# A change to a kernel

A Trainium2 kernel in raw Bass. Each change is traced through the code before it is run; then its result is given, and at the end why.

## The inputs

From the reference program:

~~~python
kernel_name = 'mk_hybrid_d2_jaxref_r8_0e72be'
~~~

The reference program's inputs, by name, type and shape:

~~~text
L0_attn_a_query: float32 [2, 1024, 256]
L0_attn_a_w_q: float32 [256, 2048]
L0_attn_a_b_q: float32 [2048]
L0_attn_a_w_k: float32 [256, 2048]
L0_attn_a_b_k: float32 [2048]
L0_attn_a_w_v: float32 [256, 2048]
L0_attn_a_b_v: float32 [2048]
L0_attn_a_w_o: float32 [2048, 256]
L0_attn_a_b_o: float32 [256]
L0_attn_b_Wk: float32 [256, 256]
L0_attn_b_Wv: float32 [256, 256]
L0_attn_b_Wo: float32 [256, 256]
L0_attn_b_ln_gamma: float32 [256]
L0_attn_b_ln_beta: float32 [256]
L0_ffn_w_gate_up: float32 [2048, 256]
L0_ffn_w_proj: float32 [256, 1024]
L1_attn_a_Wq: float32 [256, 256]
L1_attn_a_Wk: float32 [64, 256]
L1_attn_a_Wv: float32 [64, 256]
L1_attn_a_Wo: float32 [256, 256]
L1_attn_b_Wq: float32 [2048, 256]
L1_attn_b_Wk: float32 [2048, 256]
L1_attn_b_Wv: float32 [2048, 256]
L1_attn_b_Wo: float32 [256, 2048]
L1_ffn_SU_ug: float32 [256]
L1_ffn_SU_dp: float32 [1024]
L1_ffn_Wscale_ug: float32 [2048]
L1_ffn_Wscale_dp: float32 [256]
L1_ffn_W_up: float32 [1024, 256]
L1_ffn_W_gate: float32 [1024, 256]
L1_ffn_W_down: float32 [256, 1024]
~~~

## The kernel

This version passes the check below. Parts that the changes do not touch are left out, as marked.

~~~python
from contextlib import ExitStack
import concourse.bass as bass
from concourse import mybir
F32 = mybir.dt.float32
F32R = mybir.dt.float32r
BF16 = mybir.dt.bfloat16
ALU = mybir.AluOpType
ACT = mybir.ActivationFunctionType
AX = mybir.AxisListType
P = 128
BATCH, SEQ, D = 2, 1024, 256
TOK = BATCH * SEQ
NT = TOK // P
QT = SEQ // P
# ... lines 15 to 31 left out
    def sb(self, name, shape, dt=F32):
        return self.ctx.enter_context(self.nc.sbuf_tensor(f"{self.name}_{name}", shape, dt))
    def ps(self, name, shape, dt=F32):
        return self.ctx.enter_context(self.nc.psum_tensor(f"{self.name}_{name}", shape, dt))
    def sem(self, name):
        self.sems.append(self.nc.alloc_semaphore(f"{self.name}_{name}"))
        return self.sems[-1]
    def clear(self):
        for sem in self.sems:
# ... lines 41 to 45 left out
def layer_norm(nc, name, src, dst, consts, gamma_beta=None):
    split = isinstance(dst, list)
# ... lines 48 to 58 left out
        low_done = s.sem("low")
        block = s.block()
# ... lines 61 to 103 left out
        def _(pe):
            for g in range(NG):
                if g >= 2:
                    pe.wait_ge(low_done if split else copy_done, (g - 1) * DC)
                pe.wait_ge(xn_done, g * GT + GT)
                for c in range(DC):
                    for j in range(GT):
                        mm = nc.tensor.transpose(turned[g % 2][c][:, j * P:(j + 1) * P],
                                                 xn[g % 2][:, j, c * P:(c + 1) * P], consts["ident"][:, :])
                mm.then_inc(turn_done, 1)
def causal_attention(nc, name, X, consts, pack, cap_dram, slopes=None, out_bias=None):
# ... lines 115 to 122 left out
    with Scope(nc, name) as s:
        raw = s.sb("raw", [P, RAW])
        wqk = [[s.sb(f"wqk{e}{p}", [P, 4 * DH], F32R) for p in "hl"] for e in range(2)]
        wv = [s.sb(f"wv{p}", [P, DC, 2 * DH], F32R) for p in "hl"]
        wo = [[s.sb(f"wo{i}{p}", [P, 2, D], F32R) for p in "hl"] for i in range(2)]
        bqk = [s.sb(f"bqk{i}", [P, 4]) for i in range(2)]
        XT = [s.sb(f"XT{p}", [P, DC, SEQ], F32R) for p in "hl"]
        q = [[s.sb(f"q{i}{p}", [P, SEQ], F32R) for p in "hl"] for i in range(2)]
        k = [[s.sb(f"k{i}{p}", [P, SEQ], F32R) for p in "hl"] for i in range(2)]
        V = [[s.sb(f"V{i}{p}", [P, QT, 2 * DH], F32R) for p in "hl"] for i in range(2)]
        prob = [s.sb(f"prob{i}", [P, (i + 5) * P]) for i in range(4)]
        pT = [[s.sb(f"pT{i}{p}", [P, 6 + 2 * i, 2 * P], F32R) for p in "hl"] for i in range(2)]
        aT = [[s.sb(f"aT{i}{p}", [P, 2 * P], F32R) for p in "hl"] for i in range(2)]
        part = [s.sb(f"part{i}", [P, 2, D]) for i in range(2)]
# ... lines 137 to 139 left out
        rinv = s.sb("rinv", [P, 2 * QT])
# ... lines 141 to 149 left out
            bvT = [s.sb(f"bvT{p}", [P, 2, P], F32R) for p in "hl"]
# ... lines 151 to 155 left out
        full, high_done, low_done, o_out = s.sem("full"), s.sem("high_done"), s.sem("low_done"), s.sem("o_out")
# ... lines 157 to 160 left out
        block = s.block()
# ... lines 162 to 216 left out
        QK = {e: slice(e * 4 * DH, (e + 1) * 4 * DH) for e in range(2)}
        WV = slice(8 * DH, 12 * DH)
# ... lines 219 to 223 left out
            def load(m):
                if m > 0:
                    sp.wait_ge(wl_done, w_no[m - 1, "o"])
                    if (m - 1, "bv") in w_no:
                        sp.wait_ge(wl_done, w_no[m - 1, "bv"])
                sp.dma_start(raw[:, :], pack[m % (HEADS // 2)]).then_inc(raw_in, 16)
# ... lines 230 to 594 left out
        raw_in, cast_done, mag_done, mean_done, step = (s.sem(x) for x in ("raw", "cast", "mag", "mean", "step"))
        sc_done, out_done, put_done = s.sem("sc"), s.sem("out"), s.sem("put")
        block = s.block()
        dflat = dst.rearrange("p c n -> p (c n)")
        @block.sync
        def _(sp):
            sp.dma_start(raw[:, :], w_dram).then_inc(raw_in, 16)
# ... lines 602 to 619 left out
        def _(pe):
            for i in range(n):
                pe.wait_ge(mag_done, i + 1)
                if i >= 2:
                    pe.wait_ge(sc_done, i - 1)
                nc.tensor.matmul(mean[i % 2][:, :], consts["group"][:, :], mag[:, i % 2, :],
                                 start=True, stop=True).then_inc(mean_done, 1)
# ... lines 627 to 650 left out
def swiglu(nc, name, X, XT, consts, w1, w2, rms, weights_in=None):
    H, L = 0, 1
    with Scope(nc, name) as s:
        GT = 4
        NG = NT // GT
        N = GT * P
        sil = [s.sb(f"sil{i}", [P, N]) for i in range(2)]
        hf = [s.sb(f"hf{i}", [P, N]) for i in range(2)]
        hT = [s.sb(f"hT{p}", [P, FC, N], F32R) for p in "hl"]
# ... lines 660 to 666 left out
        low_done = s.sem("low_done")
# ... lines 668 to 680 left out
        block = s.block()
        @block.tensor
        def _(pe):
# ... lines 684 to 696 left out
                    mm = nc.tensor.matmul(ssp[:, j:j + 1], sq[f % 2][:, j * P:(j + 1) * P], consts["ones"][:, 0:1],
                                          start=(f == 0 and j == 0), stop=(f == FC - 1), skip_group_check=True)
                mm.then_inc(ss_done, 1)
            with pe.Fori(0, NG) as g:
# ... lines 701 to 716 left out
                for i in range(2):
                    for j in range(2):
                        t = 2 * i + j
                        for f in range(FC):
# ... lines 721 to 726 left out
                            mm = product(yp[i][:, j * D:(j + 1) * D], terms, f == 0, f == FC - 1)
# ... lines 728 to 731 left out
        def _(act):
# ... lines 733 to 737 left out
            def high(g, f):
# ... lines 739 to 759 left out
            if rms:
                act.wait_ge(ss_out, NG + 1)
                nc.scalar.activation(std[:, :], ssq[:, :], ACT.Sqrt, bias=consts["eps"][:, 1:2],
                                     scale=1.0 / FF).then_inc(std_done, 1)
        @block.vector
        def _(dve):
            for sm in (h_done, low_done) + ((ss_out,) if rms else (y_out,)):
                dve.sem_inc(sm, 1)
            def low(g, f):
# ... lines 769 to 799 left out
def hadamard_weights(nc, name, consts, io, w1, w2):
    with Scope(nc, name) as s:
# ... lines 802 to 809 left out
        high_done, low_done, half_done = s.sem("high"), s.sem("low"), s.sem("half")
        acc = [s.ps(f"acc{i}", [P, NCOL]) for i in range(2)]
        w_in, dn_in, fold, mixed, done = (s.sem(x) for x in ("w_in", "dn_in", "fold", "mixed", "done"))
        block = s.block()
# ... lines 814 to 816 left out
        def _(sp):
            sp.dma_start(wdn[0][:, :, :], io["dn1"]).then_inc(dn_in, 16)
            sp.dma_start(wug[:, :, :], io["ug1"]).then_inc(w_in, 16)
            sp.dma_start(had[:, :, :], io["had"]).then_inc(w_in, 16)
            sp.dma_start(sc1[:, :], io["sc1"]).then_inc(w_in, 16)
            sp.dma_start(sc2[:, :], io["sc2"]).then_inc(w_in, 16)
            sp.dma_start(su[:, :], io["su"]).then_inc(w_in, 16)
        @block.tensor
        def _(pe):
            pe.wait_ge(w_in, 80)
            for k in range(n1 + n2):
                if k >= 2:
                    pe.wait_ge(done, k - 1)
                if k < n1:
                    ci, n = divmod(k, 2 * FF // NCOL)
                    for cj in range(DC):
                        mm = nc.tensor.matmul(acc[k % 2][:, :], had[:, ci & cj, :],
                                              wug[:, cj, n * NCOL:(n + 1) * NCOL],
                                              start=(cj == 0), stop=(cj == DC - 1))
                else:
# ... lines 837 to 839 left out
                    mm = nc.tensor.matmul(acc[k % 2][:, :], had[:, 2, :],
# ... lines 841 to 852 left out
        def _(dve):
            dve.wait_ge(w_in, 80)
            for k in range(n1 + n2):
# ... lines 856 to 864 left out
                else:
# ... lines 866 to 868 left out
                    nc.vector.scalar_tensor_tensor(out[:, D:2 * D], acc[k % 2][:, D:2 * D],
                                                   su[:, DC + c + 1:DC + c + 2], sc2[:, :],
                                                   ALU.mult, ALU.mult).then_inc(done, 1)
        def place(parts1, parts2, k):
            if k < n1:
                ci, n = divmod(k, 2 * FF // NCOL)
                return parts1[:, ci, n * NCOL:(n + 1) * NCOL]
            c = 2 * (k - n1)
            return parts2[:, c:c + 2, :].rearrange("p c n -> p (c n)")
        @block.scalar
        def _(act):
            for k in range(n1 + n2):
                act.wait_ge(done, k + 1)
                nc.scalar.activation(place(w1[0], w2[0], k), full[k % 2][:, :], ACT.Copy).then_inc(high_done, 1)
        @block.gpsimd
        def _(pool):
            fold_chunks(pool)
            for k in range(n1 + n2):
                pool.wait_ge(high_done, k + 1)
                nc.gpsimd.tensor_tensor(place(w1[1], w2[1], k), full[k % 2][:, :],
                                        place(w1[0], w2[0], k).bitcast(F32), ALU.subtract).then_inc(low_done, 1)
def rotary_features(nc, name, XT, jobs, table):
    with Scope(nc, name) as s:
        N = 512
        cs = s.sb("cs", [P, 2, SEQ])
        w_sb = []
        for k, (dst, w_dram, M, tiles) in enumerate(jobs):
# ... lines 896 to 901 left out
        block = s.block()
        work = [(k, m, n) for k, job in enumerate(jobs) for m in range(job[3]) for n in range(TOK // N)]
        @block.sync
        def _(sp):
            sp.dma_start(cs[:, :, :], table).then_inc(w_in, 16)
            for k, job in enumerate(jobs):
                sp.dma_start(w_sb[k][:, :, :, :], job[1]).then_inc(w_in, 16)
        @block.tensor
        def _(pe):
            pe.wait_ge(w_in, 16 * (1 + len(jobs)))
            for i, (k, m, n) in enumerate(work):
                M = jobs[k][2]
                if i >= 2:
                    pe.wait_ge(mul_done, 2 * (i - 1))
                for v, bank in enumerate((pa, pb)):
                    for c in range(DC):
                        mm = nc.tensor.matmul(bank[i % 2][0:M, :], w_sb[k][:, v, c, m * M:(m + 1) * M],
                                              XT[:, c, n * N:(n + 1) * N], start=(c == 0), stop=(c == DC - 1))
                mm.then_inc(pe_done, 1)
        @block.vector
        def _(dve):
            dve.wait_ge(w_in, 16 * (1 + len(jobs)))
            for i, (k, m, n) in enumerate(work):
                M, pos = jobs[k][2], n * N % SEQ
# ... lines 926 to 928 left out
                nc.vector.tensor_tensor(ta[i % 2][0:M, :], pa[i % 2][0:M, :], cs[0:M, 0, pos:pos + N],
                                        ALU.mult).then_inc(mul_done, 1)
                nc.vector.tensor_tensor(tb[i % 2][0:M, :], pb[i % 2][0:M, :], cs[0:M, 1, pos:pos + N],
                                        ALU.mult).then_inc(mul_done, 1)
        @block.gpsimd
        def _(pool):
            for i, (k, m, n) in enumerate(work):
                dst, M = jobs[k][0], jobs[k][2]
                pool.wait_ge(mul_done, 2 * (i + 1))
                nc.gpsimd.tensor_tensor(dst[0:M, m, n * N:(n + 1) * N], ta[i % 2][0:M, :], tb[i % 2][0:M, :],
                                        ALU.add).then_inc(add_done, 1)
def project_tokens(nc, name, XT, w_dram, width, put):
    with Scope(nc, name) as s:
# ... lines 942 to 944 left out
        block = s.block()
        @block.sync
        def _(sp):
            sp.dma_start(w[:, :, :], w_dram).then_inc(w_in, 16)
        @block.tensor
        def _(pe):
            pe.wait_ge(w_in, 16)
            for t in range(NT):
                if t >= 4:
                    pe.wait_ge(out_done, t - 3)
                for c in range(DC):
                    mm = nc.tensor.matmul(acc[t % 4][:, :], XT[:, c, t * P:(t + 1) * P], w[:, c, :],
                                          start=(c == 0), stop=(c == DC - 1))
                mm.then_inc(pe_done, 1)
        @block.vector
        def _(dve):
            for t in range(NT):
                dve.wait_ge(pe_done, t + 1)
                put(t, acc[t % 4]).then_inc(out_done, 1)
def turn(nc, name, src, dst, consts, to_features):
    with Scope(nc, name) as s:
        bank = [s.ps(f"bank{i}", [P, 4 * P]) for i in range(4)]
        pe_done, out_done = s.sem("pe"), s.sem("out")
        block = s.block()
        work = [(c, g) for g in range(NT // 4) for c in range(DC)]
# ... lines 970 to 974 left out
        def _(pe):
            for i, (c, g) in enumerate(work):
                if i >= 4:
                    pe.wait_ge(out_done, i - 3)
                for j in range(4):
                    t = 4 * g + j
                    mm = nc.tensor.transpose(bank[i % 4][:, j * P:(j + 1) * P],
                                             tok(src, c, t) if to_features else feat(src, c, t), consts["ident"][:, :])
                mm.then_inc(pe_done, 1)
        @block.scalar
        def _(act):
            for i, (c, g) in enumerate(work):
                act.wait_ge(pe_done, i + 1)
                if to_features:
                    out = dst[:, c, g * 4 * P:(g + 1) * 4 * P]
                    nc.scalar.activation(out, bank[i % 4][:, :], ACT.Copy).then_inc(out_done, 1)
# ... lines 991 to 1003 stand in the diff
        with Scope(nc, name + "p") as p:
            qf = p.sb("qf", [P, 2, TOK])
            kf = p.sb("kf", [P, 1, TOK])
            rotary_features(nc, name + "r", XT, [(qf, io["wq1"], P, 2), (kf, io["wk1"], 64, 1)], io["rope1"])
            with Scope(nc, name + "z") as z:
                zd = z.sem("zd")
                block = z.block()
                @block.gpsimd
                def _(pool):
                    nc.gpsimd.memset(Vx[:, :, :, HD:32], 0.0).then_inc(zd, 1)
                    pool.wait_ge(zd, 1)
                    nc.gpsimd.memset(Vx[:, :, :, HD:HD + 1], 1.0).then_inc(zd, 1)
            project_tokens(nc, name + "v", XT, io["wv1"], NKV * HD,
# ... lines 1017 to 1291 stand in the diff
def delta_rule(nc, name, X, XT, consts, io):
    C = 16
    NC = P // C
    NCH = BATCH * DC
    with Scope(nc, name) as o:
        kT = o.sb("kT", [P, DC, TOK])
        KV = o.sb("KV", [P, NT, DC, 2, P])
        rotary_features(nc, name + "r", XT, [(kT, io["wk0"], P, 2)], io["rope0"])
        project_tokens(nc, name + "v", XT, io["wv0"], D, lambda t, ps: nc.vector.tensor_copy(
            KV[:, t, :, 1, :], ps[:, :].rearrange("p (c n) -> p c n", n=P)))
        turn(nc, name + "k", kT, lambda c, g: KV[:, 4 * g:4 * g + 4, c, 0, :], consts, False)
        with Scope(nc, name + "m") as s:
            masks = s.sb("masks", [P, NC])
            hm = s.sb("hm", [P, 2, P])
            MK = [s.sb(f"MK{i}", [P, NC, P]) for i in range(2)]
# ... lines 1307 to 1309 left out
            U = [s.ps(f"U{q}", [P, 4 * P]) for q in range(NCH)]
            Z = [s.ps(f"Z{i}", [P, NCH, P]) for i in range(2)]
            PP = [s.ps(f"PP{i}", [P, 2, 2, P]) for i in range(2)]
# ... lines 1313 to 1326 left out
            def _(sp):
                sp.dma_start(masks[:, :], io["chunk"]).then_inc(m_in, 16)
                sp.dma_start(hm[:, :, :], io["hm"]).then_inc(m_in, 16)
            @block.scalar
            def _(act):
                act.sem_inc(z_out, 2)
                act.wait_ge(m_in, 32)
                def mask_k(t, q):
# ... lines 1335 to 1337 left out
                    for j in range(NC):
                        nc.scalar.activation(MK[q % 2][:, j, :],
                                             KV[:, bass.ds(t + b * QT, 1), c, 0, :].rearrange("p a n -> p (a n)"),
                                             ACT.Copy, scale=masks[:, j:j + 1]).then_inc(mk_done, 1)
# ... lines 1342 to 1371 left out
            def _(pe):
                def product(t, p):
# ... lines 1374 to 1378 left out
                    for e in range(2):
                        mm = nc.tensor.matmul(PP[p % 2][:, e, :, :], MK[q % 2][:, 2 * pair + e, :],
                                              KV[:, bass.ds(t + b * QT, 1), c, :, :].rearrange("p a v n -> p (a v n)"),
                                              start=True, stop=True)
                    mm.then_inc(pp_done, 1)
# ... lines 1384 to 1408 left out
            def _(dve):
                dve.wait_ge(m_in, 32)
                for q in range(NCH):
                    nc.vector.tensor_copy(W[q][0][:, :], consts["ident"][:, :]).then_inc(w_done, 1)
# ... lines 1413 to 1446 left out
        block = s.block()
        @block.sync
        def _(sp):
            for dst, tile in zip(kept, tiles):
                sp.dma_start(dst, tile.rearrange("p c n -> p (c n)").bitcast(F32)).then_inc(kept_done, 16)
# ... lines 1452 to 1454 left out
        block = s.block()
        @block.sync
        def _(sp):
            sp.wait_ge(sem, value)
# ... lines 1459 to 1462 left out
        block = s.block()
        @block.sync
        def _(sp):
            for src, tile in zip(kept, tiles):
                sp.dma_start(tile.rearrange("p c n -> p (c n)").bitcast(F32), src).then_inc(back_in, 16)
    scope.ctx.callback(scope.clear)
    return back_in
def program(nc, io, out):
    with Scope(nc, "all") as s:
        X = s.sb("X", [P, NT, D])
        ident = s.sb("ident", [P, P])
        eps = s.sb("eps", [P, 2])
        ones = s.sb("ones", [P, 2])
# ... lines 1476 to 1478 left out
        consts = {"gamma_beta": gamma_beta, "ident": ident, "eps": eps, "ones": ones, "group": group,
                  "minus_half": minus_half}
        with Scope(nc, "load") as l:
# ... lines 1482 to 1484 left out
            def _(sp):
                sp.dma_start(X[:, :, :], io["x"]).then_inc(x_in, 16)
                sp.dma_start(ident[:, :], io["ident"]).then_inc(x_in, 16)
                sp.dma_start(group[:, :], io["group"]).then_inc(x_in, 16)
                sp.dma_start(gamma_beta[:, :], io["gamma_beta"]).then_inc(x_in, 16)
                sp.wait_ge(x_in, 64)
            @block.gpsimd
            def _(pool):
                nc.gpsimd.memset(eps[:, 0:1], LN_EPS).then_inc(made, 1)
                nc.gpsimd.memset(eps[:, 1:2], FLT_EPS).then_inc(made, 1)
                nc.gpsimd.memset(ones[:, :], 1.0).then_inc(made, 1)
                nc.gpsimd.memset(minus_half[:, :], -0.5).then_inc(made, 1)
        def parts(scope, name, shape):
            return [scope.sb(name + p, shape, F32R) for p in "hl"]
        causal_attention(nc, "at1", X, consts, io["pack0"], io["cap0"], out_bias=io["bo"])
        with Scope(nc, "tern") as t:
# ... lines 1501 to 1504 left out
            with Scope(nc, "s2") as o:
                XT = parts(o, "XT", [P, DC, TOK])
                layer_norm(nc, "ln2", X, XT, consts)
                swiglu(nc, "ff2", X, XT, consts, w1, w2, True)
            with Scope(nc, "s3") as o:
                XT = o.sb("XT", [P, DC, TOK])
                layer_norm(nc, "ln3", X, XT, consts)
                delta_rule(nc, "dr3", X, XT, consts, io)
            with Scope(nc, "s4") as o:
                XT = parts(o, "XT", [P, DC, TOK])
                layer_norm(nc, "ln4", X, XT, consts)
                swiglu(nc, "ff4", X, XT, consts, w1, w2, True)
        with Scope(nc, "s5") as o:
            XT = o.sb("XT", [P, DC, TOK])
            layer_norm(nc, "ln5", X, XT, consts)
            grouped_attention(nc, "ga5", X, XT, consts, io)
        kept = [nc.dram_tensor(f"kept{i}", (P, n), F32, kind="Internal").ap()
                for i, n in enumerate((DC * 2 * FF, DC * 2 * FF, FC * D, FC * D))]
        with Scope(nc, "hada") as t:
            w1 = parts(t, "w1", [P, DC, 2 * FF])
            w2 = parts(t, "w2", [P, FC, D])
            XT = parts(t, "XT", [P, DC, TOK])
# ... lines 1527 to 1532 left out
        with Scope(nc, "back") as t:
            w1 = parts(t, "w1", [P, DC, 2 * FF])
            w2 = parts(t, "w2", [P, FC, D])
            XT = parts(t, "XT", [P, DC, TOK])
# ... lines 1537 to 1539 left out
        with Scope(nc, "save") as l:
# ... lines 1541 to 1543 left out
            def _(sp):
                sp.dma_start(out, X[:, :, :]).then_inc(saved, 16)
                sp.wait_ge(saved, 16)
def kernel(**inputs):
# ... lines 1548 to 1551 left out
    np = _np
# ... lines 1553 to 1556 left out
    def pack(wq, wk, wv, wo, bq, bk, bv):
        n = HEADS // 2
        def cols(w):
# ... lines 1560 to 1567 left out
    zeros = np.zeros(HEADS * DH, f32)
# ... lines 1569 to 1593 left out
    def rotary(w, width):
        wt = w.T
        swapped = wt.reshape(D, -1, 2, width // 2)[:, :, ::-1, :].reshape(D, -1)
        return np.ascontiguousarray(np.stack([chunks(wt), chunks(swapped)], axis=1))
    h = np.array([[1]], f32)
    while len(h) < P:
        h = np.block([[h, h], [h, -h]]).astype(f32)
    same = key // 16 == query // 16
    arrays.update({
        "gamma_beta": np.ascontiguousarray(np.concatenate(
            [a["L0_attn_b_ln_gamma"].reshape(DC, P).T, a["L0_attn_b_ln_beta"].reshape(DC, P).T], axis=1)),
        "rope0": rope(16), "wk0": rotary(a["L0_attn_b_Wk"], 16),
        "wv0": np.ascontiguousarray(chunks(a["L0_attn_b_Wv"].T)),
        "wo0": np.ascontiguousarray(chunks(a["L0_attn_b_Wo"].T)),
        "chunk": (np.arange(P)[:, None] // 16 == np.arange(8)[None, :]).astype(f32),
        "hm": np.ascontiguousarray(np.stack([same * f32(-2.0 / 256), same * f32(2.0 / 256)], axis=1).astype(f32)),
# ... lines 1610 to 1617 stand in the diff
        "sc1": np.ascontiguousarray(np.broadcast_to(
            np.concatenate([a["L1_ffn_Wscale_ug"][FF:], a["L1_ffn_Wscale_ug"][:FF]]), (P, 2 * FF))),
        "sc2": np.ascontiguousarray(np.broadcast_to(a["L1_ffn_Wscale_dp"], (P, D))),
        "su": np.ascontiguousarray(np.concatenate(
            [a["L1_ffn_SU_ug"].reshape(DC, P).T, a["L1_ffn_SU_dp"].reshape(FC, P).T], axis=1)),
        "pack1": pack(a["L1_attn_b_Wq"].T, a["L1_attn_b_Wk"].T, a["L1_attn_b_Wv"].T, a["L1_attn_b_Wo"].T,
                      zeros, zeros, zeros),
    })
    nc = _bacc.Bacc("TRN2", target_bir_lowering=False, num_devices=1)
    io = {k: nc.dram_tensor(f"in_{k}", v.shape, _mybir.dt.from_np(v.dtype), kind="ExternalInput").ap()
          for k, v in arrays.items()}
    out = nc.dram_tensor("out_0", (P, NT, D), F32, kind="ExternalOutput").ap()
    program(nc, io, out)
    r = _run(nc, [{f"in_{k}": v for k, v in arrays.items()}], core_ids=[0])
    y = r.results[0]["out_0"]
    return np.ascontiguousarray(y.transpose(1, 0, 2)).reshape(BATCH, SEQ, D)
~~~

## The check

Each version is built for the chip and then run in the instruction-level simulator with its race detector on. The run must end, and the outputs must be finite and agree with the reference within bounds. A version can fail by a data race, a semaphore race, a deadlock, NaN or inf, wrong values, a read of memory that it has not written, or a refusal by the build. The simulator fills memory that was never written with NaN and refuses most reads of bytes that still belong to an earlier tile. The race detector takes semaphore waits and drains, with what follows from them, as order. Queue order serves between TensorE's matmuls and transposes, except in the row-tile case below; on another engine it does not order a compute instruction's write after an earlier compute instruction's read, whatever the distance. It also counts as data races, when nothing orders them, two engines on one PSUM bank and 32-partition quadrant, reads included; two matmuls from different row tiles of one tiling mode into one bank and quadrant; and two Pool instructions in which different Q7 cores both read or both write the same 16 partitions, the cores being counted from each operand's start partition. A wait on an engine's compute instruction covers its earlier compute instructions. Most reads of SBUF or PSUM bytes last written under another tensor's name are refused, padding included.

## Change 1, to the kernel above

~~~diff
--- before.py
+++ after.py
@@ -991,13 +991,13 @@
                 else:
                     nc.scalar.activation(dst(c, g), bank[i % 4][:, :].rearrange("p (t n) -> p t n", n=P),
                                          ACT.Copy).then_inc(out_done, 1)
-NSTACK = 9 * 8
+NROW = 24
 def grouped_attention(nc, name, X, XT, consts, io):
     NKV, NQ, HD = 8, 4, 8
     NUNIT = BATCH * NKV
     scale = HD ** -0.5
-    qs = nc.dram_tensor(f"{name}_qs", (NKV * NQ, 3, HD, TOK), BF16, kind="Internal").ap()
-    ks = nc.dram_tensor(f"{name}_ks", (NKV, 3, HD, TOK), BF16, kind="Internal").ap()
+    qs = nc.dram_tensor(f"{name}_qs", (NKV * NQ, 3, HD, TOK), F32R, kind="Internal").ap()
+    ks = nc.dram_tensor(f"{name}_ks", (NKV, 3, HD, TOK), F32R, kind="Internal").ap()
     with Scope(nc, name) as o:
         AO = o.sb("AO", [P, NT, D])
         Vx = o.sb("Vx", [P, NT, NKV, 32])
@@ -1017,275 +1017,213 @@
                            lambda t, ps: nc.vector.tensor_copy(Vx[:, t, :, 0:HD],
                                                                ps[:, :].rearrange("p (k d) -> p k d", d=HD)))
             with Scope(nc, name + "s") as s:
-                N = 2048
-                rem = [s.sb(f"rem{i}", [P, N]) for i in range(3)]
-                part = [s.sb(f"part{i}", [P, 3, N], BF16) for i in range(3)]
-                cast_done, rem_done, stored = s.sem("cast"), s.sem("rem"), s.sem("stored")
+                part = [[s.sb(f"part{i}{x}", [P, TOK], F32R) for x in "hl"] for i in range(3)]
+                cast_done, low_done, stored = s.sem("cast"), s.sem("low"), s.sem("stored")
                 block = s.block()
-                work = [(qf, 0, P), (qf, 1, P), (kf, 0, 64)]
+                work = [(qf, 0, P), (kf, 0, 64), (qf, 1, P)]
                 @block.scalar
                 def _(act):
-                    for k in range(3):
-                        for i, (src, m, M) in enumerate(work):
-                            if k:
-                                act.wait_ge(rem_done, 3 * (k - 1) + i + 1)
-                            x = rem[i][0:M, :] if k else src[0:M, m, :]
-                            nc.scalar.activation(part[i][0:M, k, :], x, ACT.Copy).then_inc(cast_done, 1)
+                    for i, (src, m, M) in enumerate(work):
+                        nc.scalar.activation(part[i][0][0:M, :], src[0:M, m, :], ACT.Copy).then_inc(cast_done, 1)
                 @block.vector
                 def _(dve):
-                    for k in range(2):
-                        for i, (src, m, M) in enumerate(work):
-                            dve.wait_ge(cast_done, 3 * k + i + 1)
-                            x = rem[i][0:M, :] if k else src[0:M, m, :]
-                            nc.vector.tensor_tensor(rem[i][0:M, :], x, part[i][0:M, k, :],
-                                                    ALU.subtract).then_inc(rem_done, 1)
+                    for i, (src, m, M) in enumerate(work):
+                        dve.wait_ge(cast_done, i + 1)
+                        nc.vector.tensor_tensor(part[i][1][0:M, :], src[0:M, m, :],
+                                                part[i][0][0:M, :].bitcast(F32), ALU.subtract).then_inc(low_done, 1)
                 @block.sync
                 def _(sp):
-                    for k in range(3):
-                        for i, (src, m, M) in enumerate(work):
-                            sp.wait_ge(cast_done, 3 * k + i + 1)
-                            dst = qs[m * 16:(m + 1) * 16, k] if i < 2 else ks[:, k]
-                            sp.dma_start(dst, part[i][0:M, k, :]).then_inc(stored, 16)
+                    for i, (src, m, M) in enumerate(work):
+                        high, low = (part[i][x][0:M, :] for x in (0, 1))
+                        out = ks if i == 1 else qs[m * 16:(m + 1) * 16]
+                        sp.wait_ge(cast_done, i + 1)
+                        sp.dma_start(out[:, 0], high).then_inc(stored, 16)
+                        sp.dma_start(out[:, 2] if i == 1 else out[:, 1], high).then_inc(stored, 16)
+                        sp.wait_ge(low_done, i + 1)
+                        sp.dma_start(out[:, 1] if i == 1 else out[:, 2], low).then_inc(stored, 16)
                     sp.wait_ge(stored, 16 * 9)
         with Scope(nc, name + "m") as s:
-            Q = [s.sb(f"Q{i}", [P, NQ * SEQ], BF16) for i in range(2)]
-            K = [s.sb(f"K{i}", [P, SEQ], BF16) for i in range(2)]
-            Vu = [s.sb(f"Vu{i}", [P, QT, 32]) for i in range(2)]
-            NR = 8
-            pr = [s.sb(f"pr{i}", [P, 512]) for i in range(NR)]
-            nm = [s.sb(f"nm{i}", [P, NQ * QT]) for i in range(2)]
-            mrem = s.sb("mrem", [NQ * QT, 2, P])
-            mpart = s.sb("mpart", [NQ * QT, 3, P], BF16)
+            NH = 2 * NUNIT
+            PER = QT * NQ
+            NE = NH * PER
+            LEAD = 10
+            NR = 12
+            Q = [s.sb(f"Q{i}", [P, SEQ], F32R) for i in range(2)]
+            Qx = [s.sb(f"Qx{i}", [P, SEQ], F32R) for i in range(2)]
+            K = [s.sb(f"K{i}", [P, SEQ], F32R) for i in range(2)]
+            pr = s.sb("pr", [P, NR, 512])
+            nm = [s.sb(f"nm{i}", [P, 4 * NQ]) for i in range(2)]
+            mpart = [s.sb(f"mpart{x}", [4 * NQ, P], F32R) for x in "hl"]
             Ot = s.sb("Ot", [P, 512])
             rinv = s.sb("rinv", [P, 4, NQ])
             Mb = [s.ps(f"M{i}", [P, SEQ]) for i in range(2)]
-            Eb = [s.ps(f"E{i}", [P, 512]) for i in range(2)]
+            Eb = s.ps("E", [P, 3, 512])
             Ob = s.ps("O", [P, 512])
-            Tb = s.ps("T", [P, 512])
-            fixed_in = s.sem("fixed_in")
+            ones_in = s.sem("ones_in")
             q_in = [s.sem(f"q_in{i}") for i in range(2)]
-            zero_done = s.sem("zero")
-            m_done = s.sem("m_done")
-            nm_done = s.sem("nm_done")
-            nmT_done = s.sem("nmT_done")
-            mp_done = s.sem("mp_done")
-            ms_in = s.sem("ms_in")
-            vu_done = s.sem("vu_done")
-            s_done = s.sem("s_done")
-            e_done = s.sem("e_done")
-            pv_done = s.sem("pv_done")
-            o_out = s.sem("o_out")
-            oT_done = s.sem("oT_done")
+            m_done, m_read, split_done, max_in = s.sem("m_done"), s.sem("m_read"), s.sem("split_done"), s.sem("max_in")
+            s_done, e_done, pv_done, o_out = s.sem("s_done"), s.sem("e_done"), s.sem("pv_done"), s.sem("o_out")
             ri_done = s.sem("ri_done")
-            ao_done = s.sem("ao_done")
             block = s.block()
-            NST = 2 * QT
-            NE = NST * NQ
-            NM = NQ * QT
-            PER_LOAD = 16 * (3 + 3 + 1)
-            M_AT = [0, 0, 3, 2, 3, 2, 3, 2, 3, 3, 3, 3, 3, 2, 0, 0]
-            T_AT = 14
-            assert sum(M_AT[:T_AT]) == NM and len(M_AT) == NST
+            at_step = {}
+            for h in range(NH):
+                first = PER * (h - 1) - LEAD
+                for r in range(4 * NQ):
+                    at_step.setdefault(first + 2 * r, []).append(("row", h, r))
+                at_step.setdefault(first + PER, []).insert(0, ("max", h, 0))
+                at_step.setdefault(PER * (h + 1) + 9, []).append(("out", h, 0))
+            START, END = min(at_step), max(at_step) + 1
+            items = [x for t in range(START, END) for x in at_step.get(t, [])]
+            no = {x: i for i, x in enumerate(items)}
+            groups = [(e, min(e + (2, 0, 1)[e % 3], NE)) for e in range(NE) if e % 3 != 1]
+            group_of = {e: g for g, (a, b) in enumerate(groups) for e in range(a, b)}
+            def place(h):
+                n, qh = divmod(h, 2)
+                b, kv = divmod(n, NKV)
+                return n, b, kv, qh
             @block.sync
             def _(sp):
                 for i in range(2):
-                    sp.dma_start(K[i][NSTACK:P, :], io["krows"]).then_inc(fixed_in, 16)
-                sp.wait_ge(zero_done, 2)
-                def load(b, kv, slot):
-                    cols = bass.ds(b * SEQ, SEQ)
-                    for i in range(3):
-                        sp.dma_start(K[slot][24 * i:24 * i + 24, :],
-                                     ks[bass.ds(kv, 1), i, :, cols].broadcast_to([3, HD, SEQ])
-                                     ).then_inc(q_in[slot], 16)
-                        src = qs[bass.ds(kv * NQ, NQ), :, :, cols].rearrange("h j d n -> (j d) h n")
-                        sp.dma_start(Q[slot][24 * i:24 * i + 24, :].rearrange("p (h n) -> p h n", n=SEQ),
-                                     src).then_inc(q_in[slot], 16)
-                    sp.dma_start(Q[slot][NSTACK:NSTACK + 3, :], io["zrows"]).then_inc(q_in[slot], 16)
-                def maxima(n, slot):
-                    for k in range(3):
-                        sp.wait_ge(mp_done, n * 5 + (2 * k + 1))
-                        sp.dma_start(Q[slot][NSTACK + k:NSTACK + k + 1, :].rearrange("o (a n) -> o a n", n=P),
-                                     mpart[:, k, :]).then_inc(ms_in, 16)
-                load(0, 0, 0)
-                load(0, 1, 1)
-                maxima(0, 0)
-                maxima(1, 1)
-                for b in range(BATCH):
-                    with sp.Fori(1 if b == 0 else 0, NKV // 2) as i:
-                        for slot in range(2):
-                            n = i * 2 + (b * NKV + slot)
-                            sp.wait_ge(s_done, n * NE - NE)
-                            load(b, i * 2 + slot, slot)
-                            maxima(n, slot)
-            @block.gpsimd
-            def _(pool):
-                def copy_v(b, kv, slot):
-                    nc.gpsimd.tensor_copy(Vu[slot][:, :, :],
-                                          Vx[:, b * QT:(b + 1) * QT, bass.ds(kv, 1), :]
-                                          .rearrange("p t a e -> p t (a e)")).then_inc(vu_done, 1)
-                copy_v(0, 0, 0)
-                copy_v(0, 1, 1)
-                for b in range(BATCH):
-                    with pool.Fori(1 if b == 0 else 0, NKV // 2) as i:
-                        for slot in range(2):
-                            n = i * 2 + (b * NKV + slot)
-                            pool.wait_ge(pv_done, n * NST + (2 - NST))
-                            copy_v(b, i * 2 + slot, slot)
+                    for j in range(NQ):
+                        sp.dma_start(K[i][32 * j + NROW:32 * j + NROW + 2, :],
+                                     io["krows"].bitcast(F32R)).then_inc(ones_in, 16)
+                def load(n):
+                    b, kv = divmod(n, NKV)
+                    cols = slice(b * SEQ, (b + 1) * SEQ)
+                    for j in range(NQ):
+                        rows = slice(32 * j, 32 * j + NROW)
+                        sp.dma_start(K[n % 2][rows, :],
+                                     ks[kv, :, :, cols].rearrange("a d n -> (a d) n")).then_inc(q_in[n % 2], 16)
+                        sp.dma_start(Q[n % 2][rows, :],
+                                     qs[kv * NQ + j, :, :, cols].rearrange("a d n -> (a d) n")
+                                     ).then_inc(q_in[n % 2], 16)
+                        sp.dma_start(Qx[n % 2][rows, :],
+                                     qs[kv * NQ + (j + 2) % NQ, :, :, cols].rearrange("a d n -> (a d) n")
+                                     ).then_inc(q_in[n % 2], 16)
+                def maxima(h):
+                    n, _, _, qh = place(h)
+                    sp.wait_ge(split_done, 2 * h + 2)
+                    for x in range(2):
+                        for j in range(NQ):
+                            row = 32 * j + NROW + x
+                            sp.dma_start(Q[n % 2][row:row + 1, qh * 512:(qh + 1) * 512].rearrange("o (a n) -> o a n", n=P),
+                                         mpart[x][4 * j:4 * j + 4, :]).then_inc(max_in, 16)
+                load(0)
+                load(1)
+                for h in range(NH):
+                    n, _, _, qh = place(h)
+                    maxima(h)
+                    if qh == 0 and 1 <= n < NUNIT - 1:
+                        sp.wait_ge(s_done, group_of[h * PER - 1] + 1)
+                        load(n + 1)
             @block.tensor
             def _(pe):
-                pe.sem_inc(pv_done, 2)
-                pe.sem_inc(oT_done, 1)
-                def row_scores(i, slot, k):
-                    n = i * 2 + slot
-                    if k == 0:
-                        pe.wait_ge(q_in[slot], i * PER_LOAD + PER_LOAD)
-                    pe.wait_ge(nm_done, n * NM + (k + 1))
-                    for lo in range(0, SEQ, 512):
-                        mm = nc.tensor.matmul(Mb[k % 2][:, lo:lo + 512], Q[slot][:, k * P:(k + 1) * P],
-                                              K[slot][:, lo:lo + 512], start=True, stop=True)
+                def item(x):
+                    kind, h, r = x
+                    n, b, kv, qh = place(h)
+                    i = no[x]
+                    out = Mb[i % 2]
+                    if i >= 2:
+                        pe.wait_ge(m_read, i - 1)
+                    if kind == "row":
+                        j, a = divmod(r, 4)
+                        q0 = qh * 512 + a * P
+                        if qh == 0 and r == 0:
+                            pe.wait_ge(q_in[n % 2], 16 * 12 * (n // 2 + 1))
+                        for x, (g, src) in enumerate(((j, Q), ((j + 2) % NQ, Qx))):
+                            rows = slice(32 * g, 32 * g + NROW)
+                            mm = nc.tensor.matmul(out[:, x * 512:(x + 1) * 512], src[n % 2][rows, q0:q0 + P],
+                                                  K[n % 2][rows, x * 512:(x + 1) * 512], start=True, stop=True)
+                    elif kind == "max":
+                        pe.wait_ge(m_read, no["row", h, 4 * NQ - 1] + 1)
+                        mm = nc.tensor.transpose(out[0:4 * NQ, 0:P], nm[h % 2][:, :], consts["ident"][:, :])
+                    else:
+                        pe.wait_ge(o_out, h + 1)
+                        for c in range(4):
+                            mm = nc.tensor.transpose(out[:, c * P:(c + 1) * P], Ot[:, c * P:(c + 1) * P],
+                                                     consts["ident"][:, :])
                     mm.then_inc(m_done, 1)
-                def turn_maxima(n, slot):
-                    pe.wait_ge(nm_done, n * NM + (NM + 2))
-                    if not (isinstance(n, int) and n == 0):
-                        pe.wait_ge(ao_done, n * 2)
-                    nc.tensor.transpose(Tb[0:NM, 0:P], nm[slot][:, :], consts["ident"][:, :]).then_inc(nmT_done, 1)
-                def key_scores(n, slot, k, j):
-                    e = k * NQ + j
-                    qh, kt = divmod(k, QT)
-                    pe.wait_ge(e_done, n * NE + (e + 1))
-                    nc.tensor.matmul(Eb[e % 2][:, :], K[slot][:, kt * P:(kt + 1) * P],
-                                     Q[slot][:, j * SEQ + qh * 512:j * SEQ + qh * 512 + 512],
-                                     start=True, stop=True).then_inc(s_done, 1)
-                def values(n, slot, k):
-                    qh, kt = divmod(k, QT)
-                    if kt == 0:
-                        pe.wait_ge(o_out, n * 2 + (qh + 1))
-                    if k == 0:
-                        pe.wait_ge(vu_done, n + 1)
+                def key_scores(g):
+                    if g >= 2:
+                        pe.wait_ge(e_done, g - 1)
+                    for e in range(*groups[g]):
+                        h, k = divmod(e, PER)
+                        kt, j = divmod(k, NQ)
+                        n, b, kv, qh = place(h)
+                        if k == 0:
+                            pe.wait_ge(max_in, 16 * 2 * NQ * (h + 1))
+                        rows = slice(32 * j, 32 * j + NROW + 2)
+                        mm = nc.tensor.matmul(Eb[:, e % 3, :], K[n % 2][rows, kt * P:(kt + 1) * P],
+                                              Q[n % 2][rows, qh * 512:(qh + 1) * 512], start=True, stop=True)
+                    mm.then_inc(s_done, 1)
+                def values(k):
+                    h, kt = divmod(k, QT)
+                    n, b, kv, qh = place(h)
+                    if kt == 0 and h >= 1:
+                        pe.wait_ge(o_out, h)
+                    pe.wait_ge(e_done, group_of[k * NQ + NQ - 1] + 1)
                     for j in range(NQ):
-                        e = k * NQ + j
-                        pe.wait_ge(e_done, n * NE + (e + 3))
-                        mm = nc.tensor.matmul(Ob[32 * j:32 * j + 32, :], Vu[slot][:, kt, :], pr[e % NR][:, :],
-                                              start=(kt == 0), stop=(kt == QT - 1))
+                        mm = nc.tensor.matmul(Ob[32 * j:32 * j + 32, :], Vx[:, b * QT + kt, kv, :],
+                                              pr[:, (k * NQ + j) % NR, :], start=(kt == 0), stop=(kt == QT - 1))
                     mm.then_inc(pv_done, 1)
-                def turn_out(n, qh, following):
-                    pe.wait_ge(o_out, n * 2 + (qh + 2))
-                    pe.wait_ge(ao_done, n * 2 + (qh + 1))
-                    pe.wait_ge(mp_done, n * 5 + (10 if qh and following else 5))
-                    for q in range(4):
-                        mm = nc.tensor.transpose(Tb[:, q * P:(q + 1) * P], Ot[:, q * P:(q + 1) * P],
-                                                 consts["ident"][:, :])
-                    mm.then_inc(oT_done, 1)
-                def unit(i, slot, following, first=False):
-                    n = i * 2 + slot
-                    pe.wait_ge(ms_in, n * 48 + 48)
-                    done = 0
-                    for k in range(NST):
-                        for j in range(NQ):
-                            key_scores(n, slot, k, j)
-                            if following and j < M_AT[k]:
-                                row_scores(i + slot, 1 - slot, done)
-                                done += 1
-                        if k == 0 and not first:
-                            turn_out(n - 1, 1, True)
-                        if k >= 1:
-                            values(n, slot, k - 1)
-                        if k == QT + 2:
-                            turn_out(n, 0, following)
-                        if k == T_AT and following:
-                            turn_maxima(n + 1, 1 - slot)
-                    values(n, slot, NST - 1)
-                pe.wait_ge(fixed_in, 32)
-                for k in range(NM):
-                    row_scores(0, 0, k)
-                turn_maxima(0, 0)
-                unit(0, 0, True, first=True)
-                unit(0, 1, True)
-                with pe.Fori(1, NUNIT // 2 - 1) as i:
-                    unit(i, 0, True)
-                    unit(i, 1, True)
-                unit(NUNIT // 2 - 1, 0, True)
-                unit(NUNIT // 2 - 1, 1, False)
-                turn_out(NUNIT - 1, 1, False)
+                pe.wait_ge(ones_in, 16 * 2 * NQ)
+                for t in range(START, END):
+                    for e in (t,):
+                        if 0 <= e < NE and groups[group_of[e]][0] == e:
+                            key_scores(group_of[e])
+                    for x in at_step.get(t, []):
+                        item(x)
+                    if 0 <= t - 7 < NE and (t - 7) % NQ == 0:
+                        values((t - 7) // NQ)
             @block.scalar
             def _(act):
-                act.sem_inc(e_done, 2)
-                act.sem_inc(o_out, 1)
-                def copy_o(n, qh):
-                    act.wait_ge(pv_done, n * NST + (QT * (qh + 1) + 2))
-                    act.wait_ge(oT_done, n * 2 + (qh + 1))
+                def copy_o(h):
+                    act.wait_ge(pv_done, QT * (h + 1))
+                    if h >= 1:
+                        act.wait_ge(m_done, no["out", h - 1, 0] + 1)
                     nc.scalar.activation(Ot[:, :], Ob[:, :], ACT.Copy).then_inc(o_out, 1)
-                with act.Fori(0, NUNIT // 2) as i:
-                    for slot in range(2):
-                        n = i * 2 + slot
-                        for k in range(NST):
-                            for j in range(NQ):
-                                e = k * NQ + j
-                                act.wait_ge(s_done, n * NE + (e + 1))
-                                if j == 0:
-                                    act.wait_ge(pv_done, n * NST + (k + 1))
-                                nc.scalar.activation(pr[e % NR][:, :], Eb[e % 2][:, :], ACT.Exp,
-                                                     scale=scale).then_inc(e_done, 1)
-                            if k == QT:
-                                copy_o(n, 0)
-                        copy_o(n, 1)
+                copied = 0
+                for g, (a, b) in enumerate(groups):
+                    act.wait_ge(s_done, g + 1)
+                    k = (b - 1 - NR) // NQ
+                    if k >= 0:
+                        act.wait_ge(pv_done, k + 1)
+                    nc.scalar.activation(pr[:, a % NR:a % NR + b - a, :].rearrange("p a n -> p (a n)"),
+                                         Eb[:, a % 3:a % 3 + b - a, :].rearrange("p a n -> p (a n)"),
+                                         ACT.Exp, scale=scale).then_inc(e_done, 1)
+                    if b >= PER * (copied + 1) + 7 and copied < NH - 1:
+                        copy_o(copied)
+                        copied += 1
+                copy_o(NH - 1)
             @block.vector
             def _(dve):
-                for i in range(2):
-                    nc.vector.memset(Q[i][64:P, :], 0.0).then_inc(zero_done, 1)
-                dve.sem_inc(nm_done, 2)
-                dve.sem_inc(ao_done, 1)
-                def maximum(n, slot, k):
-                    dve.wait_ge(m_done, n * NM + (k + 1))
-                    nc.vector.tensor_reduce(nm[slot][:, k:k + 1], Mb[k % 2][:, :], AX.X, ALU.max,
-                                            negate=True).then_inc(nm_done, 1)
-                def split(n, slot):
-                    dve.wait_ge(nmT_done, n + 1)
-                    if not (isinstance(n, int) and n == 0):
-                        dve.wait_ge(ms_in, n * 48)
-                    src = Tb[0:NM, 0:P]
-                    nc.vector.tensor_copy(mpart[:, 0, :], src).then_inc(mp_done, 1)
-                    dve.wait_ge(mp_done, n * 5 + 1)
-                    nc.vector.tensor_tensor(mrem[:, 0, :], src, mpart[:, 0, :], ALU.subtract).then_inc(mp_done, 1)
-                    dve.wait_ge(mp_done, n * 5 + 2)
-                    nc.vector.tensor_copy(mpart[:, 1, :], mrem[:, 0, :]).then_inc(mp_done, 1)
-                    dve.wait_ge(mp_done, n * 5 + 3)
-                    nc.vector.tensor_tensor(mrem[:, 1, :], mrem[:, 0, :], mpart[:, 1, :],
-                                            ALU.subtract).then_inc(mp_done, 1)
-                    dve.wait_ge(mp_done, n * 5 + 4)
-                    nc.vector.tensor_copy(mpart[:, 2, :], mrem[:, 1, :]).then_inc(mp_done, 1)
-                def output(n, b, kv, qh):
-                    dve.wait_ge(oT_done, n * 2 + (qh + 2))
-                    heads = Tb[:, :].rearrange("p (q j e) -> p q j e", q=4, j=NQ)
-                    nc.vector.reciprocal(rinv[:, :, :], heads[:, :, :, HD]).then_inc(ri_done, 1)
-                    dve.wait_ge(ri_done, n * 2 + (qh + 1))
-                    out = AO[:, b * QT + qh * 4:b * QT + qh * 4 + 4, bass.ds(kv * (NQ * HD), NQ * HD)]
-                    nc.vector.tensor_tensor(out.rearrange("p q (j d) -> p q j d", d=HD), heads[:, :, :, 0:HD],
-                                            rinv[:, :, :].unsqueeze(3).broadcast_to([P, 4, NQ, HD]),
-                                            ALU.mult).then_inc(ao_done, 1)
-                def unit(b, kv, slot, following):
-                    n = kv + b * NKV
-                    done = 0
-                    for k in range(NST):
-                        for _ in range(M_AT[k] if following else 0):
-                            maximum(n + 1, 1 - slot, done)
-                            done += 1
-                        if k == QT + 2:
-                            output(n, b, kv, 0)
-                        if k == T_AT and following:
-                            split(n + 1, 1 - slot)
-                    output(n, b, kv, 1)
-                for k in range(NM):
-                    maximum(0, 0, k)
-                split(0, 0)
-                for b in range(BATCH):
-                    last = b == BATCH - 1
-                    with dve.Fori(0, NKV // 2 - last) as i:
-                        unit(b, i * 2, 0, True)
-                        unit(b, i * 2 + 1, 1, True)
-                    if last:
-                        unit(b, NKV - 2, 0, True)
-                        unit(b, NKV - 1, 1, False)
+                for x in items:
+                    kind, h, r = x
+                    n, b, kv, qh = place(h)
+                    i = no[x]
+                    src = Mb[i % 2]
+                    dve.wait_ge(m_done, i + 1)
+                    if kind == "row":
+                        nc.vector.tensor_reduce(nm[h % 2][:, r:r + 1], src[:, :], AX.X, ALU.max,
+                                                negate=True).then_inc(m_read, 1)
+                    elif kind == "max":
+                        if h >= 1:
+                            dve.wait_ge(max_in, 16 * 2 * NQ * h)
+                        nc.vector.tensor_copy(mpart[0][:, :], src[0:4 * NQ, 0:P]).then_inc(split_done, 1)
+                        dve.wait_ge(split_done, 2 * h + 1)
+                        nc.vector.tensor_tensor(mpart[1][:, :], src[0:4 * NQ, 0:P], mpart[0][:, :].bitcast(F32),
+                                                ALU.subtract).then_inc(split_done, 1)
+                        dve.wait_ge(split_done, 2 * h + 2)
+                        dve.sem_inc(m_read, 1)
+                    else:
+                        heads = src[:, 0:512].rearrange("p (q j e) -> p q j e", q=4, j=NQ)
+                        nc.vector.reciprocal(rinv[:, :, :], heads[:, :, :, HD]).then_inc(ri_done, 1)
+                        dve.wait_ge(ri_done, h + 1)
+                        t0 = b * QT + qh * 4
+                        out = AO[:, t0:t0 + 4, kv * NQ * HD:(kv + 1) * NQ * HD]
+                        nc.vector.tensor_tensor(out.rearrange("p q (j d) -> p q j d", d=HD), heads[:, :, :, 0:HD],
+                                                rinv[:, :, :].unsqueeze(3).broadcast_to([P, 4, NQ, HD]),
+                                                ALU.mult).then_inc(m_read, 1)
         turn(nc, name + "t", AO, XT, consts, True)
         project_tokens(nc, name + "o", XT, io["wo1"], D, lambda t, ps: nc.vector.tensor_tensor(
             X[:, t, :], ps[:, :], X[:, t, :], ALU.add))
@@ -1610,8 +1548,7 @@
         "rope1": rope(8), "wq1": rotary(a["L1_attn_a_Wq"], 8), "wk1": rotary(a["L1_attn_a_Wk"], 8),
         "wv1": np.ascontiguousarray(chunks(a["L1_attn_a_Wv"].T)),
         "wo1": np.ascontiguousarray(chunks(a["L1_attn_a_Wo"].T)),
-        "krows": np.concatenate([np.ones((3, SEQ), bf16), np.zeros((P - NSTACK - 3, SEQ), bf16)]),
-        "zrows": np.zeros((3, 4 * SEQ), bf16),
+        "krows": np.ones((2, SEQ), f32),
         "had": np.ascontiguousarray(np.stack([h / 16, -h / 16, h / 32, h / 32], axis=1).astype(f32)),
         "ug1": np.ascontiguousarray(np.concatenate([chunks(a["L1_ffn_W_gate"].T), chunks(a["L1_ffn_W_up"].T)], axis=2)),
         "dn1": np.ascontiguousarray(chunks(a["L1_ffn_W_down"].T)),
~~~

### Trace

1. The hunks in order.
 - `NSTACK` becomes `NROW = 24`; DRAM `qs`, `ks` go from BF16 to F32R.
 - Scope "s": `rem` and the three-way `part` become high/low F32R pairs; `work` is reordered; nine stores on `stored`.
 - Scope "m": `Vu`, `mrem`, `Tb` go; `Qx` comes; `pr` is one tile with 12 slots, `Eb` one tile with three banks; the loops are unrolled from `at_step`, with `m_read`, `split_done`, `max_in`.
 - Sync, tensor, scalar and vector bodies are rewritten; the Pool body and `ao_done`, `oT_done`, `nm_done`, `mp_done` go.
 - Host: `krows` is fp32 ones (2, 1024); `zrows` goes.

2. Scope "s". For i=1 the source is `kf`, 64 rows, and `out = ks`: high in 0 and 2, low in 1. For i=0 and 2, `qs` rows 0:16 and 16:32 take high in 0 and 1, low in 2. The stacked product is qh·kh + qh·kl + ql·kh, which is consistent. Stores of high wait `cast_done`, of low `low_done`; 3·3·16 = 144 equals `16 * 9`. `part` takes 6·8192 = 49152 bytes against 61440 for `rem` and `part` before. Closed.

3. Space in "m". PSUM: `Mb` 2·2 banks, `Eb` 3, `Ob` 1, in all 8 of 8. SBUF: Q, Qx and K at 8192 each, `pr` 24576, small tiles about 3 KiB, so about 52 KiB against 43 before. With X, XT, AO and Vx at 16 KiB each that is far from 208 KiB. It fits.

4. Are all matmul rows written? `K` rows 32j..32j+23 come from `load`, rows +24 and +25 from `krows`; PE waits `ones_in` 128 = 8·16. `Q` rows +24, +25 come from `maxima`, 8 DMAs, so 128 per h, and `key_scores` waits `16 * 2 * NQ * (h + 1)`. `Qx` is read only over 24 rows. Each load makes 12 DMAs, and the row item waits 192·(n//2+1). For head j, x=1 uses g=(j+2)%4, and `Qx` at g holds head (g+2)%4 = j. Starts 0/32/64/96 are legal row tiles. Closed.

5. Row tiles in one bank? In `item` the two matmuls are in different row tiles but in the two different banks of `Mb[i % 2]`. In `key_scores`, e and e+3 share a bank with different tiles; group g uses the banks of g-2 and waits `e_done` ≥ g-1, which is ACT's read of g-2. ACT itself waited for that group's matmuls. Ordered.

6. `pr` slots. A pair starts at a%3==0, so a%12 is 0, 3, 6 or 9 and never wraps; e=1023 is a group of one. ACT waits for `values((b-13)//4)`, the reader of slot e-12. `values(k)` waits `e_done` of the group with 4k+3. Ordered.

7. Deadlock in the step table? `values(8)` at t=39 needs `o_out` 1, which ACT gives after the group with b≥39, e=38, issued at t=38; `pv_done` 8 comes from `values(7)` at t=35. `out` of h=0 is at t=41, later than that copy. For h=1, `copy_o(1)` waits for `m_done` of `out` 0, from t=41, and comes after b≥71. At the end `values(255)` is at t=1027, `out` 31 at 1033. Every producer is issued before its waiter.

8. Reload of the slots. At n=1, h=2, SP issues `maxima(2)`, then waits for the group that holds e=63, then `load(2)` overwrites slot 0, last used by unit 0. If that group also holds e=64 it needs `max_in` for h=2, which is already issued. Rows and `Qx` reads of unit 0 are earlier in the TensorE queue. Closed.

9. `mpart` and `nm`. For h≥1 DVE waits `max_in` 128·h before it overwrites `mpart`. The TT read of `mpart[0]` by the previous h is covered by its `split_done` wait. `nm[h % 2]` was read by the transpose of h-2, whose `m_done` DVE has waited for. The "max" item gives `m_read` only after `split_done` 2h+2. One increment per item holds.

10. `rinv` is one buffer. `nc.vector.reciprocal(rinv[:, :, :], ...)` of h+1 writes what `tensor_tensor` of h reads. Does something order that write after that read? DVE queue order does not count for a write after an earlier read. The tensor_tensor signals `m_read`; only PE waits on `m_read`, and DVE comes back through `m_done`. PE at item i waits `m_read` ≥ i-1, which covers items up to i-2.
 First trip: `out` 0 is at t=41, `out` 1 at 73. Row items of h=2 run from t=22 to 52 and those of h=3 from 54, so many items lie between. PE has waited past the first `out` before it issues the second. Ordered. A middle trip is the same.

11. The last trip. Rows of h=31 start at 32·30-10 = 950 and end at 980; "max" 31 is at 982; "out" 30 at 32·31+9 = 1001; "out" 31 at 1033. There is no h=32, so nothing lies between 1001 and 1033. There are 32·18 = 576 items: max 31 is 573, out 30 is 574, out 31 is 575. For item 575 PE waits `m_read` ≥ 574, met by items 0..573. The tensor_tensor of out 30 makes the value 575, and no one waits for that.

12. Other paths from that tensor_tensor to the reciprocal of out 31? PE also waits `o_out` 32. ACT's `copy_o(31)` waits `pv_done` 256 and `m_done` 575, which is PE's transposes of out 30, not DVE's read. ACT waits on no DVE semaphore. DVE waits `m_done` 576, then issues the reciprocal; `dve.wait_ge(ri_done, h + 1)` stands after it, and the earlier `ri_done` wait covers reciprocal 30, not the tensor_tensor. SP's last waits are on `split_done` and `s_done`, both earlier. No drain stands between. The pair is unordered on `rinv`. The removed code had `pe.wait_ge(ao_done, n * 2 + (qh + 1))` in `turn_out`, which required the previous output to be complete before the next turn.

13. Does PSUM share the gap? Item 574 is in `Mb[0]`, item 575 in `Mb[1]`, different banks; the `AO` token tiles differ. Only `rinv` is exposed.

14. Forecast. Layout, counts, space and progress hold. The one fault is the last write of `rinv` by the reciprocal of h=31 against the read by the tensor_tensor of h=30, with no wait between them on any schedule. A detector that does not take DVE queue order for a write after a read should report a data race.

Verdict before the run: it fails with a data race (chance of passing: 9 in 100).

### Result

The version was refused by the build.

~~~text
ValueError: only gpsimd can initiate dmas that cast (dtypes that differ, or float32r to float32r), but attempted to cast in_=AP(tensor=SBTensorHandle(name='ga5s_part0h', shape=VecI64([128, 2048]), dtype=dt.float32r, base_partition=0, manual_sbuf_range=None, manual_base_name=None, donated_from=None), offset=0, ap=[[2048, 128], [1, 2048]], const_val=None, runtime_checks=(), dep_tracking_offset=None) to out=AP(tensor=DRamTensorHandle(name='ga5_qs', shape=VecI64([32, 3, 8, 2048]), dtype=dt.float32r, base_partition=0, manual_sbuf_range=None, manual_base_name=None, donated_from=None), offset=0, ap=[[49152, 16], [2048, 8], [1, 2048]], const_val=None, runtime_checks=(), dep_tracking_offset=None)
  line 1567, in kernel: program(nc, io, out)
  line 1458, in program: grouped_attention(nc, "ga5", X, XT, consts, io)
  line 1034, in grouped_attention: @block.sync
  line 1040, in _: sp.dma_start(out[:, 0], high).then_inc(stored, 16)
~~~

## Trying a fix

The build refuses `sp.dma_start(out[:, 0], high)`: `in_` is `ga5s_part0h`, `out` is `ga5_qs`, both float32r, and a DMA from float32r to float32r counts as a cast, which only gpsimd may initiate. Change 1 set this off by declaring `qs` and `ks` F32R and storing F32R tiles from SP. The K, Q and Qx loads, `io["krows"].bitcast(F32R)` and the `mpart` rows repeat it. A repair must make both sides F32; bitcasts move the same bytes, as the kernel's `kept` copies do, and keep SP as issuer. Steps 10 to 12 found a further, hidden fault: the last reciprocal overwrites `rinv` unordered after the previous output's read. It needs a wait on `m_read`, which counts one completion per item, so `i` covers items 0 to i-1.

~~~diff
--- before.py
+++ after.py
@@ -997,6 +997,6 @@
     NUNIT = BATCH * NKV
     scale = HD ** -0.5
-    qs = nc.dram_tensor(f"{name}_qs", (NKV * NQ, 3, HD, TOK), F32R, kind="Internal").ap()
-    ks = nc.dram_tensor(f"{name}_ks", (NKV, 3, HD, TOK), F32R, kind="Internal").ap()
+    qs = nc.dram_tensor(f"{name}_qs", (NKV * NQ, 3, HD, TOK), F32, kind="Internal").ap()
+    ks = nc.dram_tensor(f"{name}_ks", (NKV, 3, HD, TOK), F32, kind="Internal").ap()
     with Scope(nc, name) as o:
         AO = o.sb("AO", [P, NT, D])
@@ -1035,5 +1035,5 @@
                 def _(sp):
                     for i, (src, m, M) in enumerate(work):
-                        high, low = (part[i][x][0:M, :] for x in (0, 1))
+                        high, low = (part[i][x][0:M, :].bitcast(F32) for x in (0, 1))
                         out = ks if i == 1 else qs[m * 16:(m + 1) * 16]
                         sp.wait_ge(cast_done, i + 1)
@@ -1086,6 +1086,6 @@
                 for i in range(2):
                     for j in range(NQ):
-                        sp.dma_start(K[i][32 * j + NROW:32 * j + NROW + 2, :],
-                                     io["krows"].bitcast(F32R)).then_inc(ones_in, 16)
+                        sp.dma_start(K[i][32 * j + NROW:32 * j + NROW + 2, :].bitcast(F32),
+                                     io["krows"]).then_inc(ones_in, 16)
                 def load(n):
                     b, kv = divmod(n, NKV)
@@ -1093,10 +1093,10 @@
                     for j in range(NQ):
                         rows = slice(32 * j, 32 * j + NROW)
-                        sp.dma_start(K[n % 2][rows, :],
+                        sp.dma_start(K[n % 2][rows, :].bitcast(F32),
                                      ks[kv, :, :, cols].rearrange("a d n -> (a d) n")).then_inc(q_in[n % 2], 16)
-                        sp.dma_start(Q[n % 2][rows, :],
+                        sp.dma_start(Q[n % 2][rows, :].bitcast(F32),
                                      qs[kv * NQ + j, :, :, cols].rearrange("a d n -> (a d) n")
                                      ).then_inc(q_in[n % 2], 16)
-                        sp.dma_start(Qx[n % 2][rows, :],
+                        sp.dma_start(Qx[n % 2][rows, :].bitcast(F32),
                                      qs[kv * NQ + (j + 2) % NQ, :, :, cols].rearrange("a d n -> (a d) n")
                                      ).then_inc(q_in[n % 2], 16)
@@ -1107,6 +1107,7 @@
                         for j in range(NQ):
                             row = 32 * j + NROW + x
-                            sp.dma_start(Q[n % 2][row:row + 1, qh * 512:(qh + 1) * 512].rearrange("o (a n) -> o a n", n=P),
-                                         mpart[x][4 * j:4 * j + 4, :]).then_inc(max_in, 16)
+                            dst = Q[n % 2][row:row + 1, qh * 512:(qh + 1) * 512]
+                            sp.dma_start(dst.rearrange("o (a n) -> o a n", n=P).bitcast(F32),
+                                         mpart[x][4 * j:4 * j + 4, :].bitcast(F32)).then_inc(max_in, 16)
                 load(0)
                 load(1)
@@ -1217,4 +1218,5 @@
                         dve.sem_inc(m_read, 1)
                     else:
+                        dve.wait_ge(m_read, i)
                         heads = src[:, 0:512].rearrange("p (q j e) -> p q j e", q=4, j=NQ)
                         nc.vector.reciprocal(rinv[:, :, :], heads[:, :, :, HD]).then_inc(ri_done, 1)
~~~

Every DMA of these tiles becomes F32 to F32 with the same bytes, already rounded by the F32R writers or exactly 1.0. For output item i, DVE has issued exactly i increments of `m_read` before the new wait, so it can be met, and for item 575 it covers the `rinv` read by item 574. Space and DMA counts are unchanged. The remaining risk is a fault in the unrolled body, never run, such as a refused float32r row tile; passing is more likely. Chance of passing: 77 in 100.

The patched version was refused by the build.

~~~text
DOES NOT COMPILE: [INTERNAL_ERROR] [NCC_INLA001] Unhandled exception with message: === BIR verification failed ===
Reason: Instruction output is consumed by FP32r matmult I-20445 but is not rounded to FP32r
Instruction: I-19939
Opcode: DMACopy
Instruction Source: (DMACopy: I-19939)Source Kernel "kernel:"File "kernel.py",line 1088
Output index: 0
Argument AP:
Access Pattern: [[1024,2],[1,1024]]
Offset: 24576
Memory Location: {ga5m_K0}@SB<0,99360>(128x4096)#Internal DebugInfo: <ga5m_K0||[128, 1024]>
[cut]
~~~

### A second try, on top of the first

The first try's cause was right and that refusal is gone, but its patch fell short: a second build rule now shows. The message names `ga5m_K0`, offset 24576, two rows of 1024; 24576 / 1024 = 24, so this is the `krows` copy for j=0, i=0. Its bitcast makes the DMACopy's output plain float32, while an FP32r matmul reads it, and the verifier wants that output rounded. The K, Q and Qx loads and the maxima copies write through the same bitcast. This repair takes a float32r destination, which makes each copy a cast, so gpsimd must issue it. The stores in scope "s" feed no matmul directly and stay. That the `kept` copies pass is likely a limit of how the verifier tracks writers. The message is cut after its memory location.

~~~diff
--- before.py
+++ after.py
@@ -1082,9 +1082,9 @@
                 b, kv = divmod(n, NKV)
                 return n, b, kv, qh
-            @block.sync
+            @block.gpsimd
             def _(sp):
                 for i in range(2):
                     for j in range(NQ):
-                        sp.dma_start(K[i][32 * j + NROW:32 * j + NROW + 2, :].bitcast(F32),
+                        sp.dma_start(K[i][32 * j + NROW:32 * j + NROW + 2, :],
                                      io["krows"]).then_inc(ones_in, 16)
                 def load(n):
@@ -1093,10 +1093,10 @@
                     for j in range(NQ):
                         rows = slice(32 * j, 32 * j + NROW)
-                        sp.dma_start(K[n % 2][rows, :].bitcast(F32),
+                        sp.dma_start(K[n % 2][rows, :],
                                      ks[kv, :, :, cols].rearrange("a d n -> (a d) n")).then_inc(q_in[n % 2], 16)
-                        sp.dma_start(Q[n % 2][rows, :].bitcast(F32),
+                        sp.dma_start(Q[n % 2][rows, :],
                                      qs[kv * NQ + j, :, :, cols].rearrange("a d n -> (a d) n")
                                      ).then_inc(q_in[n % 2], 16)
-                        sp.dma_start(Qx[n % 2][rows, :].bitcast(F32),
+                        sp.dma_start(Qx[n % 2][rows, :],
                                      qs[kv * NQ + (j + 2) % NQ, :, :, cols].rearrange("a d n -> (a d) n")
                                      ).then_inc(q_in[n % 2], 16)
@@ -1108,5 +1108,5 @@
                             row = 32 * j + NROW + x
                             dst = Q[n % 2][row:row + 1, qh * 512:(qh + 1) * 512]
-                            sp.dma_start(dst.rearrange("o (a n) -> o a n", n=P).bitcast(F32),
+                            sp.dma_start(dst.rearrange("o (a n) -> o a n", n=P),
                                          mpart[x][4 * j:4 * j + 4, :].bitcast(F32)).then_inc(max_in, 16)
                 load(0)
~~~

Each copy into K, Q and Qx now goes from F32 to F32R on gpsimd, where a cast is allowed, and its output is float32r for the verifier. The values are already rounded or 1.0, so the cast should keep them. Pool's body in this block was empty, and the order of waits and all counts stay. Risks: the verifier may still reject a casting DMACopy, and a later check may object to the unrolled body. Chance of passing: 74 in 100.

The patched version passed the check.

The run confirms that F32 stores from SP and casting copies from gpsimd pass both build rules; it was not run on a chip. The patch cures the fault and gives up SP as issuer of the loads in scope "m". The first try's "must make both sides F32" is false for `K`, as the second refusal shows. That message names `ga5m_K0` alone; no run shows that `Q` and `Qx` fall under the same rule. The second try's remark on `kept` is a guess: no run explains why the reloads of the `kept` tensors pass with a float32 view of the destination, and the lines that use those tiles are left out. The `rinv` wait was not tested alone.

## Why change 1 failed

Two rules decide the case. The Trainium skill's DMA page says that a float32r source is read as float32, so a float32r destination always casts, and that casts belong to the GpSimd queue. For float32r, equal dtype names therefore do not make a plain copy. Before the change the BF16 tiles went to BF16 tensors, which is no cast.

The second rule is the verifier's: the copy of `krows` into `K`, which an FP32r matmul reads, has to write it as float32r, though the reloads of the `kept` tensors pass with a float32 view. With a float32 source, a float32 view of `K` escapes the cast rule and breaks this one for the `krows` copy, even though the bytes are ones. For `qs` and `ks`, which no matmul reads, the float32 view is enough. For `K`, `Q` and `Qx` the destination stays float32r and the copy goes to gpsimd. The BF16 operands of the earlier kernel came under neither rule.

On a chip. The build refuses this version, so no program exists and nothing reaches a chip.

The trace in hindsight. Step 2 went wrong. It checked the head order, the waits and the `stored` count of 144, then closed without asking whether sync may issue a DMA with an F32R destination, although step 1 had noted the change from BF16 to F32R. Step 4 made the same omission for `K`, `Q` and `Qx`: it established who writes the rows and not whether that queue may write that dtype. Step 14 is false where it calls the `rinv` race "The one fault", and its verdict of a data race missed the refusal that came first.

With the skill's statement on float32r the first refusal was decidable before the run. The stores and reloads of the `kept` tensors show the form that suits the stores, `.bitcast(F32)` on the tile. They mislead for the `krows` copy: the first try used the form there and met the verifier's rule, which no printed line announces.

The count in steps 10 to 12 stands on a recount: item 575 waits only for `m_read` 574, while the tensor_tensor that reads `rinv` for h=30 brings the value to 575. No run showed that race, since the build stopped first. The patched version closes it with `dve.wait_ge(m_read, i)` before the reciprocal. The completion of the previous output's item would be enough; the wait also covers the row and max items in between.

To carry over. When a change turns DMA operands into float32r, check the destination dtype against the issuing engine for every DMA: a float32r destination is a cast even from float32r, so it needs gpsimd. Float32 views on both sides avoid the cast, but do not serve where an FP32r matmul reads the destination and the verifier wants it written as float32r.
